# Placement of the second attention's weight loads within the sync engine's load stream of the expert phase

A Trainium2 kernel in raw Bass, reviewed for correctness before it was run.

## The reference

~~~python
import numpy as np
import jax
import jax.numpy as jnp
def _softmax(x, axis=-1):
    return jax.nn.softmax(x, axis=axis)
def _gelu(x):
    return jax.nn.gelu(x, approximate=True)
def _silu(x):
    return jax.nn.silu(x)
def _sigmoid(x):
    return jax.nn.sigmoid(x)
def _layernorm(x, axis=-1, eps=1e-05):
    m = jnp.mean(x, axis=axis, keepdims=True)
    v = jnp.var(x, axis=axis, keepdims=True)
    return (x - m) / jnp.sqrt(v + eps)
def _scatter_add(tgt, idx, src, axis=0):
    return tgt.at[idx].add(src)
def _segment_sum(src, seg, n):
    return jax.ops.segment_sum(src, seg, n)
kernel_name = 'mk_recurrent_d2_jaxref_r8_273d60'
def setup_inputs(seed: int=0):
    np.random.seed(seed)
    _w = jnp.asarray
    def _L0_attn_setup():
        import jax, jax.numpy as jnp
        import numpy as np
        NUM_HEADS = 16
        HEAD_DIM = 64
        D_MODEL = 128
        B, L = (8, 512)
        def _relative_position_encoding(seq_len, dim):
            positions = jnp.arange(seq_len, dtype=jnp.float32)[:, None]
            div_term = jnp.exp(jnp.arange(0, dim, 2, dtype=jnp.float32) * -(np.log(10000.0) / dim))
            ang = positions * div_term
            pe = jnp.zeros((seq_len, dim), dtype=jnp.float32)
            pe = pe.at[:, 0::2].set(jnp.sin(ang))
            pe = pe.at[:, 1::2].set(jnp.cos(ang))
            return pe
        key = jax.random.key(seed)
        k1, k2, k3 = jax.random.split(key, 3)
        x = jax.random.normal(k1, (B, L, D_MODEL), dtype=jnp.float32)
        w_qkv = jax.random.normal(k2, (D_MODEL, 3 * NUM_HEADS * HEAD_DIM), dtype=jnp.float32) * (1.0 / np.sqrt(D_MODEL))
        b_qkv = jnp.zeros((3 * NUM_HEADS * HEAD_DIM,), dtype=jnp.float32)
        w_out = jax.random.normal(k3, (NUM_HEADS * HEAD_DIM, D_MODEL), dtype=jnp.float32) * (1.0 / np.sqrt(NUM_HEADS * HEAD_DIM))
        b_out = jnp.zeros((D_MODEL,), dtype=jnp.float32)
        return {'x': x, 'w_qkv': w_qkv, 'b_qkv': b_qkv, 'w_out': w_out, 'b_out': b_out}
    _L0_attn_in = _L0_attn_setup()
    def _L0_ffn_setup():
        import jax, jax.numpy as jnp
        import numpy as np
        B, S, H, I, E, TOPK, KS = (4, 512, 128, 64, 16, 2, 3)
        key = jax.random.key(seed)
        ks = jax.random.split(key, 9)
        sc = 0.02
        return {'hidden_states': jax.random.normal(ks[0], (B, S, H), dtype=jnp.float32), 'router_w': jax.random.normal(ks[1], (H, E), dtype=jnp.float32) * sc, 'router_bias': jnp.zeros((E,), dtype=jnp.float32), 'expert_gate_w': jax.random.normal(ks[2], (E - 1, H, I), dtype=jnp.float32) * sc, 'expert_up_w': jax.random.normal(ks[3], (E - 1, H, I), dtype=jnp.float32) * sc, 'expert_down_w': jax.random.normal(ks[4], (E - 1, I, H), dtype=jnp.float32) * sc, 'conv_w': jax.random.normal(ks[5], (I, H, KS), dtype=jnp.float32) * sc, 'shared_up_w': jax.random.normal(ks[6], (H, I), dtype=jnp.float32) * sc, 'shared_down_w': jax.random.normal(ks[7], (I, H), dtype=jnp.float32) * sc}
    _L0_ffn_in = _L0_ffn_setup()
    def _L1_attn_setup():
        import jax, jax.numpy as jnp
        import numpy as np
        DIM = 128
        HEADS = 16
        DIM_HEAD = 64
        DIM_INNER = HEADS * DIM_HEAD
        def rms_norm(x, gamma):
            eps = 1e-12
            norm = jnp.maximum(jnp.linalg.norm(x, axis=-1, keepdims=True), eps)
            return x / norm * x.shape[-1] ** 0.5 * (gamma + 1.0)
        key = jax.random.key(seed)
        k1, k2, k3 = jax.random.split(key, 3)
        x = jax.random.normal(k1, (2, 256, DIM), dtype=jnp.float32)
        gamma = jnp.zeros((DIM,), dtype=jnp.float32)
        w_qkv = jax.random.normal(k2, (DIM, DIM_INNER * 3), dtype=jnp.float32) * DIM ** (-0.5)
        w_out = jax.random.normal(k3, (DIM_INNER, DIM), dtype=jnp.float32) * DIM_INNER ** (-0.5)
        return {'x': x, 'gamma': gamma, 'w_qkv': w_qkv, 'w_out': w_out}
    _L1_attn_in = _L1_attn_setup()
    def _L1_ffn_setup():
        import jax, jax.numpy as jnp
        import numpy as np
        D_IN, D_HID = (128, 512)
        def _ternary(key, shape):
            return jax.random.randint(key, shape, -1, 2).astype(jnp.float32)
        def _tlin(x, w, s):
            return jnp.einsum('bsi,oi->bso', x, w) * s
        key = jax.random.key(seed)
        ks = jax.random.split(key, 12)
        inv = lambda fan: 1.0 / np.sqrt(fan).astype(np.float32)
        return {'x': jax.random.normal(ks[0], (4, 256, D_IN), dtype=jnp.float32), 'w1_w': _ternary(ks[1], (D_HID, D_IN)), 'w1_s': jax.random.uniform(ks[2], (D_HID,), dtype=jnp.float32) * inv(D_IN), 'w2_w': _ternary(ks[3], (D_HID, D_IN)), 'w2_s': jax.random.uniform(ks[4], (D_HID,), dtype=jnp.float32) * inv(D_IN), 'h1_w': _ternary(ks[5], (D_HID, D_HID)), 'h1_s': jax.random.uniform(ks[6], (D_HID,), dtype=jnp.float32) * inv(D_HID), 'h2_w': _ternary(ks[7], (D_HID, D_HID)), 'h2_s': jax.random.uniform(ks[8], (D_HID,), dtype=jnp.float32) * inv(D_HID), 'w3_w': _ternary(ks[9], (D_IN, D_HID)), 'w3_s': jax.random.uniform(ks[10], (D_IN,), dtype=jnp.float32) * inv(D_HID)}
    _L1_ffn_in = _L1_ffn_setup()
    _d = {'L0_attn_x': _L0_attn_in['x'], 'L0_attn_w_qkv': _L0_attn_in['w_qkv'], 'L0_attn_b_qkv': _L0_attn_in['b_qkv'], 'L0_attn_w_out': _L0_attn_in['w_out'], 'L0_attn_b_out': _L0_attn_in['b_out'], 'L0_ffn_router_w': _L0_ffn_in['router_w'], 'L0_ffn_router_bias': _L0_ffn_in['router_bias'], 'L0_ffn_expert_gate_w': _L0_ffn_in['expert_gate_w'], 'L0_ffn_expert_up_w': _L0_ffn_in['expert_up_w'], 'L0_ffn_expert_down_w': _L0_ffn_in['expert_down_w'], 'L0_ffn_conv_w': _L0_ffn_in['conv_w'], 'L0_ffn_shared_up_w': _L0_ffn_in['shared_up_w'], 'L0_ffn_shared_down_w': _L0_ffn_in['shared_down_w'], 'L1_attn_gamma': _L1_attn_in['gamma'], 'L1_attn_w_qkv': _L1_attn_in['w_qkv'], 'L1_attn_w_out': _L1_attn_in['w_out'], 'L1_ffn_w1_w': _L1_ffn_in['w1_w'], 'L1_ffn_w1_s': _L1_ffn_in['w1_s'], 'L1_ffn_w2_w': _L1_ffn_in['w2_w'], 'L1_ffn_w2_s': _L1_ffn_in['w2_s'], 'L1_ffn_h1_w': _L1_ffn_in['h1_w'], 'L1_ffn_h1_s': _L1_ffn_in['h1_s'], 'L1_ffn_h2_w': _L1_ffn_in['h2_w'], 'L1_ffn_h2_s': _L1_ffn_in['h2_s'], 'L1_ffn_w3_w': _L1_ffn_in['w3_w'], 'L1_ffn_w3_s': _L1_ffn_in['w3_s']}
    _x0 = _d['L0_attn_x']
    _d['L0_attn_x'] = jax.random.normal(jax.random.fold_in(jax.random.key(seed), 1), (2, 1024, 128), dtype=_x0.dtype)
    del _x0
    return _d
def reference(L0_attn_x, L0_attn_w_qkv, L0_attn_b_qkv, L0_attn_w_out, L0_attn_b_out, L0_ffn_router_w, L0_ffn_router_bias, L0_ffn_expert_gate_w, L0_ffn_expert_up_w, L0_ffn_expert_down_w, L0_ffn_conv_w, L0_ffn_shared_up_w, L0_ffn_shared_down_w, L1_attn_gamma, L1_attn_w_qkv, L1_attn_w_out, L1_ffn_w1_w, L1_ffn_w1_s, L1_ffn_w2_w, L1_ffn_w2_s, L1_ffn_h1_w, L1_ffn_h1_s, L1_ffn_h2_w, L1_ffn_h2_s, L1_ffn_w3_w, L1_ffn_w3_s):
    def _L0_attn_ref(x, w_qkv, b_qkv, w_out, b_out):
        import jax, jax.numpy as jnp
        import numpy as np
        NUM_HEADS = 16
        HEAD_DIM = 64
        D_MODEL = 128
        B, L = (8, 512)
        def _relative_position_encoding(seq_len, dim):
            positions = jnp.arange(seq_len, dtype=jnp.float32)[:, None]
            div_term = jnp.exp(jnp.arange(0, dim, 2, dtype=jnp.float32) * -(np.log(10000.0) / dim))
            ang = positions * div_term
            pe = jnp.zeros((seq_len, dim), dtype=jnp.float32)
            pe = pe.at[:, 0::2].set(jnp.sin(ang))
            pe = pe.at[:, 1::2].set(jnp.cos(ang))
            return pe
        Bq, Lq, _ = x.shape
        qkv = x @ w_qkv + b_qkv
        qkv = qkv.reshape(Bq, Lq, NUM_HEADS, 3 * HEAD_DIM)
        q, k, v = jnp.split(qkv, 3, axis=-1)
        pos_enc = _relative_position_encoding(Lq, HEAD_DIM)
        k = k + pos_enc[None, :, None, :]
        scale = jnp.sqrt(jnp.float32(HEAD_DIM))
        attn = jnp.einsum('blhd,bl gd->blhg'.replace(' ', ''), q, k) / scale
        attn = jax.nn.softmax(attn, axis=-1)
        out = jnp.einsum('blhg,blgd->blhd', attn, v)
        out = out.reshape(Bq, Lq, NUM_HEADS * HEAD_DIM)
        return out @ w_out + b_out
    def _L0_ffn_ref(hidden_states, router_w, router_bias, expert_gate_w, expert_up_w, expert_down_w, conv_w, shared_up_w, shared_down_w):
        import jax, jax.numpy as jnp
        import numpy as np
        B, S, H, I, E, TOPK, KS = (4, 512, 128, 64, 16, 2, 3)
        b, s, h = hidden_states.shape
        flat = hidden_states.reshape(b * s, h)
        logits = (flat @ router_w).astype(jnp.float32) + router_bias
        probs = jax.nn.softmax(logits, axis=-1)
        top_w, top_i = jax.lax.top_k(probs, TOPK)
        norm_w = top_w / (jnp.sum(top_w, axis=-1, keepdims=True) + 1e-06)
        norm_w = norm_w.astype(hidden_states.dtype)
        combine = jnp.sum(jax.nn.one_hot(top_i, E, dtype=norm_w.dtype) * norm_w[..., None], axis=1)
        routed = combine[:, E - 1:E] * flat
        for e in range(E - 1):
            y = jax.nn.silu(flat @ expert_gate_w[e]) * (flat @ expert_up_w[e]) @ expert_down_w[e]
            routed = routed + combine[:, e:e + 1] * y
        routed = routed.reshape(b, s, h)
        x_ncw = jnp.transpose(hidden_states, (0, 2, 1))
        gate = jax.lax.conv_general_dilated(x_ncw, conv_w, window_strides=(1,), padding=[(KS - 1, 0)], dimension_numbers=('NCW', 'OIW', 'NCW'))
        gate = jnp.transpose(gate, (0, 2, 1))
        shared = jax.nn.silu(gate) * (hidden_states @ shared_up_w) @ shared_down_w
        return shared + routed
    def _L1_attn_ref(x, gamma, w_qkv, w_out):
        import jax, jax.numpy as jnp
        import numpy as np
        DIM = 128
        HEADS = 16
        DIM_HEAD = 64
        DIM_INNER = HEADS * DIM_HEAD
        def rms_norm(x, gamma):
            eps = 1e-12
            norm = jnp.maximum(jnp.linalg.norm(x, axis=-1, keepdims=True), eps)
            return x / norm * x.shape[-1] ** 0.5 * (gamma + 1.0)
        b, n, _ = x.shape
        scale = DIM_HEAD ** (-0.5)
        xn = rms_norm(x, gamma)
        qkv = xn @ w_qkv
        qkv = qkv.reshape(b, n, 3, HEADS, DIM_HEAD)
        qkv = jnp.transpose(qkv, (2, 0, 3, 1, 4))
        q, k, v = (qkv[0], qkv[1], qkv[2])
        q = q * scale
        sim = jnp.einsum('bhid,bhjd->bhij', q, k)
        attn = jax.nn.softmax(sim, axis=-1)
        out = jnp.einsum('bhij,bhjd->bhid', attn, v)
        out = jnp.transpose(out, (0, 2, 1, 3)).reshape(b, n, DIM_INNER)
        return out @ w_out
    def _L1_ffn_ref(x, w1_w, w1_s, w2_w, w2_s, h1_w, h1_s, h2_w, h2_s, w3_w, w3_s):
        import jax, jax.numpy as jnp
        import numpy as np
        D_IN, D_HID = (128, 512)
        def _ternary(key, shape):
            return jax.random.randint(key, shape, -1, 2).astype(jnp.float32)
        def _tlin(x, w, s):
            return jnp.einsum('bsi,oi->bso', x, w) * s
        h = jax.nn.silu(_tlin(x, w1_w, w1_s)) * _tlin(x, w2_w, w2_s)
        h = jax.nn.gelu(_tlin(h, h1_w, h1_s), approximate=False)
        h = jax.nn.gelu(_tlin(h, h2_w, h2_s), approximate=False)
        return _tlin(h, w3_w, w3_s)
    x = L0_attn_x
    xn = _layernorm(x, axis=-1)
    s = _L0_attn_ref(xn, L0_attn_w_qkv, L0_attn_b_qkv, L0_attn_w_out, L0_attn_b_out)
    g = _silu(_L0_ffn_ref(xn, L0_ffn_router_w, L0_ffn_router_bias, L0_ffn_expert_gate_w, L0_ffn_expert_up_w, L0_ffn_expert_down_w, L0_ffn_conv_w, L0_ffn_shared_up_w, L0_ffn_shared_down_w))
    x = x + s * g
    xn = _layernorm(x, axis=-1)
    s = _L1_attn_ref(xn, L1_attn_gamma, L1_attn_w_qkv, L1_attn_w_out)
    g = _silu(_L1_ffn_ref(xn, L1_ffn_w1_w, L1_ffn_w1_s, L1_ffn_w2_w, L1_ffn_w2_s, L1_ffn_h1_w, L1_ffn_h1_s, L1_ffn_h2_w, L1_ffn_h2_s, L1_ffn_w3_w, L1_ffn_w3_s))
    x = x + s * g
    return x
_drawn_inputs = setup_inputs
def setup_inputs(seed=0):
    import zlib
    import numpy as np
    out = dict(_drawn_inputs(seed))
    spreads = {'L0_attn_b_qkv': (0.0, 0.1),
     'L0_attn_b_out': (0.0, 0.1),
     'L0_ffn_router_bias': (0.0, 0.1),
     'L1_attn_gamma': (0.0, 0.1)}
    factors = {}
    for name, (base, spread) in spreads.items():
        noise = np.random.default_rng([zlib.crc32(name.encode()), seed]).standard_normal(out[name].shape)
        drawn = base * np.exp(spread * noise) if base else spread * noise
        out[name] = jnp.asarray(drawn.astype(out[name].dtype))
    for name, factor in factors.items():
        out[name] = (out[name] * factor).astype(out[name].dtype)
    return out
~~~

## The kernel before

This version deadlocked:

~~~text
DeadlockException: Deadlock detected!
simulate(): machine quiescent with 8 timeline(s) still parked — deadlock:
  core 0 I-11650: parked on SemWait { wait: SyncWait { sync_type: semaphore, id: 206, ant_name: Some("s_whi1"), wait_mode: sem_ge_imm, wait_value: Some(1), wait_reg: None }, receive_overhead_ns: 7 }
  core 0 I-11652: parked on DeviceAcquire { device: Engine { engine: DVE, component: WAIT_STAGE }, role: OTHER, parts: DeviceParts { mask: 65535, mode: 0 } }
  core 0 I-13938: parked on SemWait { wait: SyncWait { sync_type: semaphore, id: 171, ant_name: Some("s_hhi"), wait_mode: sem_ge_imm, wait_value: Some(9), wait_reg: None }, receive_overhead_ns: 35 }
  core 0 I-13940: parked on DeviceAcquire { device: Engine { engine: Pool, component: WAIT_STAGE }, role: OTHER, parts: DeviceParts { mask: 65535, mode: 0 } }
  core 0 I-2863: parked on SemWait { wait: SyncWait { sync_type: semaphore, id: 180, ant_name: Some("s_sum"), wait_mode: sem_ge_imm, wait_value: Some(1), wait_reg: None }, receive_overhead_ns: 12 }
  core 0 I-398: parked on SemWait { wait: SyncWait { sync_type: semaphore, id: 170, ant_name: Some("s_h"), wait_mode: sem_ge_imm, wait_value: Some(10), wait_reg: None }, receive_overhead_ns: 0 }
  core 0 I-9120: parked on SemWait { wait: SyncWait { sync_type: semaphore, id: 204, ant_name: Some("s_w1"), wait_mode: sem_ge_imm, wait_value: Some(128), wait_reg: None }, receive_overhead_ns: 8 }
[cut]
~~~

Parts that the change does not touch are left out, as marked.

~~~python
import math
from contextlib import ExitStack
import concourse.bass as bass
from concourse import mybir
F32 = mybir.dt.float32
F32R = mybir.dt.float32r
ACT = mybir.ActivationFunctionType
ALU = mybir.AluOpType
AX_X = mybir.AxisListType.X
P = 128
SEQS, LEN = 2, 1024
TOKENS = SEQS * LEN
CH = 512
CHUNKS = TOKENS // CH
HALVES = LEN // CH
HEADS, HD = 16, 64
PAIRS = HEADS // 2
STEPS = SEQS * PAIRS
KT = LEN // P
TT = CH // P
EXPERTS = 16
EPAIRS = EXPERTS // 2
HALO = 2
HID = 512
HT = HID // P
MOE_W = {"wg": EPAIRS * P, "wu": EPAIRS * P, "wd": EPAIRS * P, "wc": HALO * P}
HEAD_W = {"wo": (PAIRS, P), "bq": (2, PAIRS), "bk": (HEADS,), "pos": (LEN,), "mask_h": (P,), "mask_g": (P,)}
MLP_W = {"m1": (1, HID), "m2": (1, HID), "h1": (HT, HID), "h2": (HT, HID), "m3": (HT, P)}
LOWEST = -3.0e38
LN_EPS = 1e-5
RMS_EPS = 1e-12
SCALE = HD ** -0.5
CW = 128
LO = 32
KB = 1024
W_QK = 2 * P
W_V = W_QK + P
class Place:
    def __init__(self, nc, ctx, tag=""):
        self.nc, self.ctx, self.tag = nc, ctx, tag
    def sb(self, name, shape, dt=F32):
        return self.ctx.enter_context(self.nc.sbuf_tensor(self.tag + name, shape, dt))
    def ps(self, name, shape):
        return self.ctx.enter_context(self.nc.psum_tensor(self.tag + name, shape, F32))
    def sem(self, name):
        return self.ctx.enter_context(self.nc.semaphore(self.tag + name))
    def banks(self, *tiles):
        with ExitStack() as ctx:
            return [ctx.enter_context(self.nc.psum_tensor(n, shape, F32)) for n, shape in tiles]
# ... lines 50 to 74 left out
def first_norm(nc, c, a, x, xn, eps, weights_t, moe_raw, moe_w, w, room, at, banks,
               s_oc):
    s = Const()
    SENT = 8
    ALL = TOKENS // P
# ... lines 80 to 105 left out
    ORDER = [half + seq * HALVES for half in range(HALVES) for seq in range(SEQS)]
    E = slice(0, EXPERTS)
    SPLIT = (1, 3, 5, 7, 9, 11, 13, 14)
    PARTS = len(SPLIT)
    ROUTE = {n: i + 1 for i, n in enumerate(("sh0", "sh", "sm", "rsm", "pr", "m8", "m8b", "rep", "two", "two_eps",
                                             "rtwo", "wt", "cw"))}
    REPLACED, LARGEST = [range(0, 5), range(5, 9), range(9, 13), range(13, 16)], [range(0, 8), range(8, 12), range(12, 16)]
    MEAN, VAR, SPREAD, LOGITS, TURNED = {0: (2, 3)}, 1, {2: 2, 3: 3}, 4, {11: 0, 12: 1, 13: 2, 14: 3}
# ... lines 114 to 118 left out
    PIECE = (slice(0, P), slice(P, CH))
    TILES = (slice(0, 1), slice(1, TT))
# ... lines 121 to 172 left out
    def tensor_first_var(pe, p):
        pe.wait_ge(s_sq, p + 1)
        for seq in range(SEQS):
            for t in range(TT)[TILES[p]]:
                mm = pe.matmul(two_banks[p][:, seq, t:t + 1], squares[:, seq, tile(t)], c.mean[:, 0:1],
                               start=True, stop=True)
        mm.then_inc(s_var, 1)
    def tensor_first_spread(pe, p):
        pe.wait_ge(s_rs, p + 1)
        for seq in range(SEQS):
            for t in range(TT)[TILES[p]]:
                mm = pe.transpose(two_banks[p][:, seq, tile(t)], inverse[:, seq, t:t + 1].to_broadcast([P, P]),
                                  c.ident[:, :])
# ... lines 186 to 263 left out
    def scalar_first_root(act, p):
        act.wait_ge(s_var, p + 1)
        act.activation(norm[:, :, TILES[p]], two_banks[p][:, :, TILES[p]], ACT.Sqrt, bias=eps[:, :]).then_inc(s_sd, 1)
    def scalar(act, i):
        if i in MEAN:
# ... lines 269 to 292 left out
    def vector_inverse(dve, p):
        dve.wait_ge(s_sd, p + 1)
        dve.reciprocal(inverse[:, :, TILES[p]], norm[:, :, TILES[p]]).then_inc(s_rs, 1)
    def vector_first_norm(dve, p):
        dve.wait_ge(s_spread, p + 1)
# ... lines 298 to 371 left out
    def gpsimd(pool, i):
# ... lines 373 to 375 left out
        if i not in SPLIT:
            return
        j = SPLIT.index(i)
        if j == 0:
            pool.wait_ge(s_raw, 16 * len(moe_raw))
# ... lines 381 to 399 left out
def head_attention(nc, c, xn, w, f, room, at, banks, s_oc):
    s = Const()
    BLK = 128
    BLOCKS = LEN // BLK
    GROUPS, G = 8, 8
    FEW = G // 2
    TURN = GROUPS * G
    TURNS = LEN // TURN
    UNIT = 4
    QU = HEADS // UNIT
    UNITS = 3 * QU
# ... lines 411 to 436 left out
    s_score, s_mul, s_red, s_wide, s_o = (at.sem(n) for n in ("s_score", "s_mul", "s_red", "s_wide", "s_o"))
    s_top, s_sub, s_ex, s_sum, s_rec, s_prob, s_pt, s_ptc, s_y, s_yc = (
        at.sem(n) for n in ("s_top", "s_sub", "s_ex", "s_sum", "s_rec", "s_prob", "s_pt", "s_ptc", "s_y", "s_yc"))
    def rows(seq):
        return slice(HD * seq, HD * seq + HD)
# ... lines 442 to 461 left out
    FIRST, EACH = 2 * QU, UNITS // 2
# ... lines 463 to 531 left out
    def tensor_out(pe, n, r, part):
        if part == 0:
# ... lines 534 to 540 left out
            if n >= 1 and r == 1:
                pe.wait_ge(s_yc, n)
            if n == 0 and r == 1:
                pe.wait_ge(f.s_cen, CHUNKS)
# ... lines 545 to 728 left out
    def scalar_y(act, n):
        act.wait_ge(s_y, n + 1)
        tokens = c.y[:, :].rearrange("r (s b o g t) -> r s b o g t", s=SEQS, t=G, g=GROUPS, o=BLK // TURN)
        act.activation(tokens[:, :, n // 2, n % 2, :, :].rearrange("r s g t -> r t s g"),
                       y_ps.rearrange("r s n -> r (s n)").rearrange("r (t s g) -> r t s g", s=SEQS, t=G),
                       ACT.Copy).then_inc(s_yc, 1)
    def scalar(act, i):
        if i >= 1:
# ... lines 737 to 827 left out
    s.scalar_exp, s.scalar_out, s.scalar_turned, s.scalar_y = scalar_exp, scalar_out, scalar_turned, scalar_y
    s.s_mul, s.s_ptc, s.s_oc, s.s_yc = s_mul, s_ptc, s_oc, s_yc
    return s
def experts(nc, c, f, head, x, xn, xr, xr_hi, xr_lo, eps, weights_t, moe_w, w_rows, w_tiles, at, only, keep):
# ... lines 832 to 837 left out
    RING = 4
# ... lines 839 to 854 left out
    ALL = CHUNKS * EPAIRS
    LAST = CHUNKS - 1
    NORMS = ("sum", "gate", "gated", "new", "mean", "cen", "sq", "var", "sd", "rs", "spread", "xn",
             "rsq", "rvar", "rsd", "rclip", "rrs", "rspread", "xr", "xr_hi", "xr_lo")
    NORMS_AT = ((), (0, 1), (1, 4), (4, 6), (6, 10), (10, 12), (12, 17), (17, 19))
    FIRST = ("sq", "rsq")
    ROOTS = ("sd", "rsd")
# ... lines 862 to 865 left out
    EACH, TILES = EPAIRS + 1, len(w_tiles)
    ITEMS = CHUNKS * EACH
    def item(n):
        return n // EPAIRS * EACH + n % EPAIRS
    def w_tile(i):
        return w_tiles[i % TILES][:, :]
    def load_done(engine, i):
        engine.wait_ge(s_wload[i % 2], 32 * (i // 2 + 1))
    def sync_store(sp, k):
        sp.wait_ge(f.s_wt, k + 1)
        sp.dma_start(w_rows[k], weights_t[0:LO, k, :]).then_inc(s_wstore, 16)
    def sync_load(sp, i):
        k, e = i // EACH, i % EACH
        if e == 0:
# ... lines 880 to 882 left out
        if i == 2:
            sp.wait_ge(head.s_vo, head.VALUES)
        if i >= TILES:
            k_was, e_was = (i - TILES) // EACH, (i - TILES) % EACH
            if e_was < EPAIRS:
                sp.wait_ge(s_h, k_was * EPAIRS + e_was + 1)
# ... lines 889 to 931 left out
    def scalar_norm(act, kn, name):
        if name == "gate":
            if kn == 0:
                act.wait_ge(head.s_yc, head.TURNS)
            elif kn < LAST:
                act.wait_ge(s_xr, kn)
# ... lines 938 to 1073 left out
                scalar_norm(act, kn, name)
    def vector_x(dve):
        dve.wait_ge(s_xhi, 1)
        dve.tensor_tensor(x_lo[0][:, :], xn[:, 0, :], x_hi[0][:, :].bitcast(F32), ALU.subtract).then_inc(s_xlo, 1)
    def vector(dve, n):
        k, e = n // EPAIRS, n % EPAIRS
        if n == 0:
            dve.wait_ge(f.s_cols, 16)
            dve.tensor_scalar(gcol[:, :], c.cols[:, 1:2], 1.0, float(P) ** 0.5, ALU.add, ALU.mult).then_inc(s_gcol, 1)
        dve.wait_ge(s_u, n + 1)
        dve.wait_ge(s_sg, n + 1)
        dve.tensor_tensor(su[n % 2][:, :], sg[n % 2][:, :], u_ps[n % 2], ALU.mult).then_inc(s_su, 1)
        if n >= RING:
            dve.wait_ge(s_hlo, n - RING + 1)
        load_done(dve, item(n))
        dve.wait_ge(s_su, n + 1)
        dve.tensor_tensor(h[n % RING][:, :], su[n % 2][:, :], w_tile(item(n)), ALU.mult).then_inc(s_h, 1)
        if e == EPAIRS - 1:
            if k:
                dve.wait_ge(s_sum, k)
            load_done(dve, k * EACH + EPAIRS)
            dve.tensor_tensor(own[:, :], xn[:, k, now], w_tile(k * EACH + EPAIRS), ALU.mult).then_inc(s_own, 1)
        kn, names = norms(n)
        for name in names:
            vector_norm(dve, kn, name)
        if parts(n) is not None:
            vector_norm(dve, parts(n), "xr_lo")
    def gpsimd_xr_lo(pool, kn):
        pool.wait_ge(s_xrlo, kn)
        pool.wait_ge(s_xrhi, kn + 1)
        pool.tensor_tensor(xr_lo[:, kn, :], xr[:, kn, :], xr_hi[:, kn, :].bitcast(F32), ALU.subtract).then_inc(s_xrlo, 1)
    def gpsimd(pool, n):
        k, e = n // EPAIRS, n % EPAIRS
        t = n - 1
        if 0 <= t < ALL:
            r = t % RING
            if t >= RING:
                pool.wait_ge(s_y, t - RING + 1)
            pool.wait_ge(s_hhi, t + 1)
            pool.tensor_tensor(h_lo[r][:, :], h[r][:, :], h_hi[r][:, :].bitcast(F32), ALU.subtract).then_inc(s_hlo, 1)
        if e == 3 and k + 1 < CHUNKS:
            pool.wait_ge(s_xhi, k + 2)
            pool.tensor_tensor(x_lo[(k + 1) % 2][:, :], xn[:, k + 1, :], x_hi[(k + 1) % 2][:, :].bitcast(F32),
                               ALU.subtract).then_inc(s_xlo, 1)
    s.ALL, s.res = ALL, res
    s.tensor, s.scalar, s.vector, s.gpsimd = tensor, scalar, vector, gpsimd
    s.tensor_gates, s.tensor_down = tensor_gates, tensor_down
    s.sync_store, s.sync_load, s.ITEMS = sync_store, sync_load, ITEMS
    s.scalar_x, s.vector_x = scalar_x, vector_x
    s.tensor_norm, s.scalar_norm, s.vector_norm = tensor_norm, scalar_norm, vector_norm
    s.scalar_root_table, s.eps = scalar_root_table, eps
    s.gpsimd_xr_lo = gpsimd_xr_lo
    s.s_y, s.s_sum, s.s_own, s.s_h, s.s_sg, s.s_su = s_y, s_sum, s_own, s_h, s_sg, s_su
    s.s_gate, s.s_cen, s.s_sd, s.s_xn, s.s_rsd, s.s_xr, s.s_xrlo = s_gate, s_cen, s_sd, s_xn, s_rsd, s_xr, s_xrlo
    return s
def second_attention(nc, c, head, e, a, xr, xr_hi, xr_lo, early, pairs, late, at):
    s = Const()
    w_raw = early.sb("w_raw", [P, PAIRS, W_V])
    wo = early.sb("wo", [P, PAIRS, P])
    diag = early.sb("diag_all", [P, LEN])
    q_max = early.sb("q_max", [P, LEN], F32R)
    minus = early.sb("minus", [P, P], F32R)
    mx_part = early.sb("mx_part", [P, 2, KT, 2])
    mx_row = early.sb("mx_row", [P, 2, HD])
    w_hi, w_lo = (pairs.sb(n, [P, PAIRS, W_QK], F32R) for n in ("w_hi", "w_lo"))
    q_raw = e.res[:, :]
    TWO = 2 * P
    q_hi, q_lo, k_hi, d_hi = ([place.sb(n, [P, size], F32R) for place in (pairs, late)]
                              for n, size in (("q_hi", LEN), ("q_lo", LEN), ("k_hi", LEN), ("d_hi", LEN - TWO)))
    d_all, d_lo = [], []
    for place in (pairs, late):
        d_all.append(Region(nc, place.at).sb("d_all", [P, LEN]))
        d_lo.append(place.sb("d_lo", [P, LEN], F32R))
    k_all = early.sb("k_all", [P, LEN - TWO])
    v_cur = late.sb("v_cur", [P, 2, KT, P])
    RING = 6
    prob = late.sb("prob", [P, RING, 2, CH])
    acc = late.sb("acc", [P, HALVES, 2, CH])
    o_sum, rden, o_n = (late.sb(n, [P, HALVES, CH]) for n in ("o_sum", "rden", "o_n"))
    st_ps, mx_ps, o_ps, pj_ps = at.banks(("st_ps", [P, 2, 2, CH]), ("mx_ps", [P, 2, CH]), ("o_ps", [P, CH]),
                                         ("pj_ps", [P, CH]))
    s_fill, s_rowfill, s_w, s_wo, s_whi, s_wlo = (
        at.sem(n) for n in ("s_fill", "s_rowfill", "s_w1", "s_wo", "s_whi1", "s_wlo"))
    s_pj, s_first = at.sem("s_pj"), at.sem("s_first")
    s_st, s_exp, s_acc, s_pv = (at.sem(n) for n in ("s_st", "s_exp", "s_acc", "s_pv"))
    s_mx, s_mxr, s_row, s_max = (at.sem(n) for n in ("s_mx", "s_mxr", "s_row", "s_max"))
    s_v, s_den, s_osum, s_rcp, s_on, s_out = (
        at.sem(n) for n in ("s_v", "s_den", "s_osum", "s_rcp", "s_on", "s_out"))
    s_qhi, s_lo, s_khi, s_kall, s_d = (at.sem(n) for n in ("s_qhi", "s_lo", "s_khi", "s_kall", "s_d"))
    s_qraw = at.sem("s_qraw")
    s_dhi, s_dlo = (at.sem(n) for n in ("s_dhi", "s_dlo"))
    BATCHES = 8
    ADDS = 14
    RCPS = 4
    INVERT = {6: (0, 0, 0), 7: (0, 1, 0), 0: (0, 2, -1), 1: (0, 3, -1),
              2: (1, 0, -1), 3: (1, 1, -1), 4: (1, 2, -1), 5: (1, 3, -1)}
    QK = (("qk", 1, 0), ("qk", 0, 0), ("qk", 0, 1), ("qk", 1, 1))
    SLOT_CUT = 12
    BEFORE = (QK[0], QK[1], QK[2], ("tr", 1), QK[3], ("v", 0), ("v", 1), ("tr", 0))
    AFTER = {1: ("den", 1), 3: ("out", 0), 5: ("den", 0), 7: ("out", 1)}
    AHEAD = {**{u: 1 for u in QK}, ("v", 0): 1, ("v", 1): 1, ("tr", 0): 1, ("tr", 1): 0, ("den", 0): 0,
             ("den", 1): -1, ("out", 0): -1, ("out", 1): -1}
    MX = [(i, keys) for first in (0, TT) for keys in range(2) for i in range(first, first + TT)]
    LAST = CHUNKS - 1
    NORMS_AT = {(0, 0): ("mean",), (0, 1): ("cen", "sq"), (0, 2): ("var", "sd"), (0, 3): ("rs", "spread"),
                (0, 4): ("xn", "rsq", "rvar", "rsd"), (0, 6): ("rclip", "rrs"), (0, 7): ("rspread",),
                (1, 0): ("xr",), (1, 1): ("xr_hi",)}
    XR_LO_AT = 2, KT
    ROOTS = ("sd", "rsd")
# ... lines 1183 to 1189 left out
        return (q, AFTER[b]) if 0 <= q < STEPS else None
    def maximum(m, b, second):
        n = 2 * (BATCHES * m + b + 5) + second - 1
        return (n // 16, n % 16) if 0 <= n < 16 * STEPS else None
    def maxima_there(m, b):
        if not three(m, b):
            return None
        q, n = maximum(m, b, 1)
        return q, ("max", n)
    def unit_there(m, b):
        return None if three(m, b) else before(m, b)
    def norm_at(m, b):
        return [(LAST, ("norm", n)) for n in NORMS_AT.get((m, b), ()) if n in ("mean", "var", "spread", "rvar", "rspread")]
    def three(m, b):
        return m >= 1 and b % (BATCHES // 2) != 0 and BATCHES * m + b < BATCHES * (STEPS - 1) + 3
    def batch_of(q, n):
        return divmod((16 * q + n + 1) // 2 - 5, BATCHES)
    def second_there(q, n):
        return n % 2 == 0 and three(*batch_of(q, n))
    def apart(q, n):
        return three(*batch_of(q, n))
    first_out, all_out, count = {}, {}, 0
    for q in range(STEPS):
        for n in range(16):
            first_out[q, n] = count + 1
            count += 2 if apart(q, n) else 1
            all_out[q, n] = count
    MXR_END = count
    def aside(q, u):
        if u not in BEFORE:
            return False
        b = BEFORE.index(u)
        return three(q - AHEAD[u], b)
    turns = [(0, QK[3]), (0, ("v", 0)), (0, ("v", 1)), (0, QK[2]), (0, ("tr", 0))]
    turns += [u for m in range(STEPS + 1) for b in range(BATCHES)
              for u in [before(m, b), after(m, b)] + norm_at(m, b) if u]
    pj_uses = turns[:4]
    pj_uses += [u for m in range(STEPS + 1) for b in range(BATCHES)
                for u in [maxima_there(m, b), unit_there(m, b), after(m, b)] + norm_at(m, b) if u and u[1] != ("norm", "mean")]
    turn_of = {turn: n for n, turn in enumerate(pj_uses)}
    count_of = {turn: n + 1 for n, turn in enumerate([t for t in turns if t[1][0] != "norm"])}
    def half_of(half):
        return slice(half * CH, half * CH + CH)
    def rows(h):
        return slice(HD * h, HD * h + HD)
    def chunk(q, half):
        return q // PAIRS * HALVES + half
    def sync(sp):
        sp.wait_ge(head.s_yc, head.TURNS)
        for p in range(PAIRS):
            sp.dma_start(w_raw[:, p, :], a["w1"][p, :, :]).then_inc(s_w, 16)
        sp.wait_ge(s_fill, 1)
        sp.dma_start(diag[0:KT, :], a["diag"]).then_inc(s_wo, 16)
        sp.dma_start(diag[HD:HD + KT, :], a["diag"]).then_inc(s_wo, 16)
        for p in range(PAIRS):
            sp.dma_start(wo[:, p, :], a["wo1"][p, :, :]).then_inc(s_wo, 16)
    def bank_free(pe, turn):
        if turn == 0:
            pe.wait_ge(e.s_xr, LAST)
            return
        unit_out(pe, *pj_uses[turn - 1])
    def unit_out(pe, q, u):
        if u[0] == "max":
            pe.wait_ge(s_mxr, all_out[q, u[1]])
        elif u[0] == "qk":
            _, t, half = u
            if t and q == 0:
                pe.wait_ge(s_kall, half + 1)
            else:
                pe.wait_ge(s_d if t else s_lo, 2 * q + half + 1)
        elif u[0] == "tr":
            pe.wait_ge(s_max, 2 * q + u[1] + 1)
        elif u[0] == "v":
            pe.wait_ge(s_v, 2 * q + u[1] + 1)
        elif u[0] == "den":
            pe.wait_ge(s_den, 2 * q + u[1] + 1)
        elif u[0] == "out":
            pe.wait_ge(s_out, 2 * q + u[1] + 1)
        elif u[1] == "var":
            pe.wait_ge(e.s_sd, CHUNKS)
        elif u[1] == "spread":
            pe.wait_ge(e.s_xn, CHUNKS)
        elif u[1] == "rvar":
            pe.wait_ge(e.s_rsd, CHUNKS)
        else:
            pe.wait_ge(e.s_xr, CHUNKS)
    def tensor_unit(pe, q, u):
        p = q % PAIRS
        to = unit_bank(q, u)
        if (q, u) == (0, QK[0]):
            pe.wait_ge(e.s_sg, e.ALL - 1)
        elif (q, u) == (0, QK[1]):
            pe.wait_ge(e.s_su, e.ALL - 1)
        elif (q, u) == (0, ("tr", 0)):
            pe.wait_ge(s_row, 1)
        elif aside(q, u):
            pe.wait_ge(s_mxr, all_out[maximum(q - AHEAD[u], BEFORE.index(u), 0)])
        else:
            bank_free(pe, turn_of[q, u])
# ... lines 1289 to 1298 left out
        elif u[0] == "v":
            for i in range(TT):
                for h in range(2):
                    mm = pe.matmul(to[rows(h), tile(i)], xr[:, chunk(q, u[1]), i * P + h * HD:i * P + h * HD + HD],
                                   w_raw[:, p, W_QK:W_V], start=True, stop=True, skip_group_check=True)
        elif u[0] == "tr":
            pe.wait_ge(s_row, 2 * q + u[1] + 1)
# ... lines 1306 to 1453 left out
    def scalar_split(act, p):
        act.wait_ge(s_w, 16 * PAIRS)
        act.activation(w_hi[:, p, :], w_raw[:, p, 0:W_QK], ACT.Copy).then_inc(s_whi, 1)
    def unit_bank(q, u):
        if q == 0 and u in QK[:2]:
            return st_ps[:, 0, QK.index(u), :]
        if (q, u) == (0, ("tr", 0)):
            return st_ps[:, 0, 0, :]
        return mx_ps[:, 1, :] if aside(q, u) else pj_ps[:, :]
    def scalar_unit(act, q, u):
        if u[0] == "qk":
# ... lines 1465 to 1467 left out
            if q == 0 and u in QK[:2]:
                act.wait_ge(s_first, QK.index(u) + 1)
            else:
                act.wait_ge(s_pj, count_of[q, u])
# ... lines 1472 to 1542 left out
    def vector_start(dve):
        dve.wait_ge(head.s_yc, head.TURNS)
        dve.memset(mx_row[:, :, :], 0.0).then_inc(s_rowfill, 1)
        dve.memset(mx_part[:, :, :, :], 0.0).then_inc(s_rowfill, 1)
    def vector_split(dve, p):
        dve.wait_ge(s_whi, p + 1)
        dve.tensor_tensor(w_lo[:, p, :], w_raw[:, p, 0:W_QK], w_hi[:, p, :].bitcast(F32), ALU.subtract).then_inc(s_wlo, 1)
    def vector_low(dve, q, u):
        _, t, half = u
# ... lines 1552 to 1636 left out
            vector_maxima(dve, *second)
        if at_b and at_b[1][0] == "tr":
            vector_spread_max(dve, *at_b)
        if at_b and at_b[1][0] == "qk":
            vector_low(dve, *at_b)
        if b == 1 and m >= 1:
            vector_normalize(dve, m - 1, 0)
        if b == 5 and m >= 1:
            vector_normalize(dve, m - 1, 1)
    def gpsimd_start(pool):
        pool.wait_ge(head.s_yc, head.TURNS)
        pool.memset(diag[:, :], 0.0).then_inc(s_fill, 1)
        pool.memset(minus[:, :].bitcast(F32), -1.0).then_inc(s_fill, 1)
    def gpsimd_begin(pool):
        pool.wait_ge(s_kall, 1)
        pool.tensor_tensor(d_lo[0][:, 0:TWO], k_all[:, 0:TWO], k_hi[0][:, 0:TWO].bitcast(F32), ALU.subtract)
        pool.tensor_tensor(d_all[0][:, TWO:CH], k_all[:, TWO:CH], k_all[:, 0:TWO], ALU.subtract).then_inc(s_d, 1)
        pool.wait_ge(s_kall, 2)
        pool.tensor_tensor(d_all[0][:, CH:LEN - TWO], k_all[:, CH:], k_all[:, TWO:CH], ALU.subtract)
        pool.tensor_tensor(d_all[0][:, LEN - TWO:], d_all[0][:, LEN - TWO:], k_all[:, CH:], ALU.subtract).then_inc(s_d, 1)
        pool.wait_ge(s_qraw, 1)
        pool.tensor_tensor(q_lo[0][:, 0:CH], q_raw, q_hi[0][:, 0:CH].bitcast(F32), ALU.subtract).then_inc(s_lo, 1)
        gpsimd_cut(pool, 0)
    def gpsimd_cut(pool, q):
        pool.wait_ge(s_dhi, q + 1)
        pool.tensor_tensor(d_lo[q % 2][:, TWO:], d_all[q % 2][:, TWO:], d_hi[q % 2][:, :].bitcast(F32), ALU.subtract)\
            .then_inc(s_dlo, 1)
    def gpsimd(pool, m, slot):
        half, j = slot // KT, slot % KT
        if slot == SLOT_CUT and m + 1 < STEPS:
            gpsimd_cut(pool, m + 1)
        if (m, slot) == XR_LO_AT:
            e.gpsimd_xr_lo(pool, LAST)
        if j == 0:
            return
        new, total = prob[:, (16 * m + slot) % RING, :, :], acc[:, half, :, :]
        if j == 1:
            old = prob[:, (16 * m + slot - 1) % RING, :, :]
            if m:
                pool.wait_ge(s_pj, count_of[m - 1, ("den", half)])
        else:
            old = total
            pool.wait_ge(s_acc, ADDS * m + 7 * half + j - 1)
        pool.wait_ge(s_exp, 16 * m + slot + 1)
        pool.tensor_tensor(total, old, new, ALU.add).then_inc(s_acc, 1)
    s.BATCHES = BATCHES
    s.sync, s.tensor, s.scalar, s.vector, s.gpsimd = sync, tensor, scalar, vector, gpsimd
    s.tensor_begin, s.scalar_begin, s.vector_begin = tensor_begin, scalar_begin, vector_begin
    s.vector_start, s.gpsimd_start, s.gpsimd_begin = vector_start, gpsimd_start, gpsimd_begin
    s.scalar_split, s.vector_split = scalar_split, vector_split
    s.s_pj, s.s_st, s.s_exp, s.s_mxr, s.s_pv, s.s_acc = s_pj, s_st, s_exp, s_mxr, s_pv, s_acc
    s.s_osum, s.s_out = s_osum, s_out
    s.V_END, s.V_HALF = count_of[STEPS - 1, ("v", 1)], count_of[PAIRS - 1, ("v", 1)]
    s.ADDS_END, s.MXR_END = ADDS * STEPS, MXR_END
    return s
def last_network(nc, c, e, t2, a, x, xn, out, raw, at, token_places, weight_place, pair_place, raw_place, late_place):
    s = Const()
    w_hi = {"h1": [token_places[i // 2][0].sb(f"h1_hi{i}", [P, HID], F32R) for i in range(HT)],
            "h2": [token_places[i // 2][1].sb(f"h2_hi{i}", [P, HID], F32R) for i in range(HT)],
            "m1": [token_places[2][0].sb("m1_hi0", [P, HID], F32R)], "m2": [token_places[2][0].sb("m2_hi0", [P, HID], F32R)],
            "m3": [token_places[2][1].sb(f"m3_hi{i}", [P, P], F32R) for i in range(HT)]}
    w_lo = {n: weight_place.sb(n + "_lo", list(t.shape), F32R) for n, t in raw.items()}
    x_hi, x_lo = (pair_place.sb(n, [P, CH], F32R) for n in ("x_hi", "x_lo"))
    RING = 3
    whole = [late_place.sb(f"whole{i}", [P, CH]) for i in range(RING)]
    act_hi, act_lo = ([[place.sb(f"act{i}{m}{part}", [P, CH], F32R) for m in range(HT)]
                       for i, place in enumerate((first, late_place, late_place))]
                      for part, first in (("hi", pair_place), ("lo", raw_place)))
    sg = [raw_place.sb(f"sgm{i}", [P, CH]) for i in range(2)]
    gate, res, fin = (late_place.sb(n, [P, CH]) for n in ("gate_m", "res_m", "fin"))
    idle = c.idle
    BANKS = 7
    bank = at.banks(*((f"bank{i}", [P, CH]) for i in range(BANKS + 1)))
    s_raw, s_hi_w, s_lo_w, s_lo_v = at.sem("s_raw2"), at.sem("s_hi_w"), at.sem("s_lo_w"), at.sem("s_lo_v")
    s_full = [at.sem(f"s_full{i}") for i in range(BANKS)]
    s_sg, s_t, s_a, s_hi, s_hi_a, s_lo = (at.sem(n) for n in ("s_sgm", "s_t", "s_a", "s_him", "s_hi_a", "s_lom"))
    s_xhi, s_xlo, s_last, s_gate, s_mul, s_fin, s_store = (
        at.sem(n) for n in ("s_xhim", "s_xlom", "s_last", "s_gatem", "s_mul", "s_fin", "s_store"))
    tiles = [(n, t) for n in ("m1", "m2", "h1", "h2", "m3") for t in range(raw[n].shape[1])]
    cut_by = {n: max(i for i, (of, _) in enumerate(tiles) if of == n) + 1 for n in raw}
    EARLY = cut_by["h1"]
    USES = 2 * HT + 2 * HT
    WHOLES = 3 * HT
    def use(k, layer, m, second=0):
        n = k * USES + (2 * m + second if layer == 0 else 2 * HT + (layer - 1) * HT + m)
        return n % BANKS, n // BANKS
    def used(n):
        k, n = n // USES, n % USES
        if n < 2 * HT:
            return k, 0, n // 2, n % 2
        return k, 1 + (n - 2 * HT) // HT, n % HT, 0
    def whole_no(k, layer, m):
        return k * WHOLES + layer * HT + m
    def col(n, m):
        return c.cols[:, 2 + n * HT + m:3 + n * HT + m]
# ... lines 1732 to 1786 left out
    PARTS = [[slice(0, CH)]] * (CHUNKS - 1) + [[slice(0, CH // 2), slice(CH // 2, CH)]]
# ... lines 1788 to 1899 left out
    def vector_last(dve, k):
        for i, of in enumerate(PARTS[k]):
# ... lines 1902 to 1907 left out
            dve.tensor_tensor(fin[:, of], x[:, k, of], res[:, of], ALU.add).then_inc(s_fin, 1)
    s.TILES, s.EARLY = len(tiles), EARLY
    s.sync_raw, s.sync_out = sync_raw, sync_out
    s.tensor_first, s.tensor_hidden, s.tensor_last = tensor_first, tensor_hidden, tensor_last
# ... lines 1912 to 1916 left out
def two_layers(nc, a, out):
    with ExitStack() as ctx:
# ... lines 1919 to 1927 left out
        eps = at.sb("eps", [P, 1])
        c.idle = at.sb("idle", [P, 1])
        XR = nc.sbuf_base
        xr = at.sb("xr", [P, CHUNKS, CH])
        xr_hi, xr_lo = (at.sb(n, [P, CHUNKS, CH], F32R) for n in ("xr_hi", "xr_lo"))
        room = Region(nc, XR)
        w = Const()
        w.wq, w.wkv = room.sb("head_wq", [P, HEADS, HD]), room.sb("head_wkv", [P, HEADS, P])
        w.wv_hi = room.sb("head_wv_hi", [P, HEADS, HD], F32R)
        w.wkv_lo = Region(nc, XR + 4 * KB).sb("head_wkv_lo", [P, HEADS, P], F32R)
        w.bv = room.sb("head_bv", [P, HEADS, HD])
        w.xv_hi, w.xv_lo = (room.sb(n, [P, 2, SEQS, P], F32R) for n in ("head_xv_hi", "head_xv_lo"))
        w.v_rows = nc.dram_tensor("v_rows", (LEN // P, P, SEQS * HEADS * HD), F32, kind="Internal").ap()
        FIRST = nc.sbuf_base
        room = Region(nc, FIRST)
        weights_t = room.sb("weights_t", [CW, CHUNKS, CH])
        moe_w, moe_raw = {}, {}
        for n, size in MOE_W.items():
            hi, start = room.sb(f"{n}_hi", [P, size], F32R), room.at
            moe_w[n] = hi, room.sb(f"{n}_lo", [P, size], F32R)
            moe_raw[n] = Region(nc, start).sb(f"{n}_raw", [P, size])
        w_tiles = [room.sb(f"w_tile{i}", [P, CH]) for i in range(2)]
        w_tiles += [Region(nc, XR + 8 * KB * i + 6 * KB).sb(f"w_tile{2 + i}", [P, CH]) for i in range(3)]
        w_rows = nc.dram_tensor("w_rows", (CHUNKS, LO, CH), F32, kind="Internal").ap()
        HEAD = room.at
        room = Region(nc, HEAD, "ha_")
        banks, = at.banks(("ha_banks", [P, 8, CH]))
        s_oc = at.sem("ha_s_oc")
        first = first_norm(nc, c, a, x, xn, eps, weights_t, moe_raw, moe_w, w, room, at,
                           banks, s_oc)
        head = head_attention(nc, c, xn, w, first, room, Place(nc, ctx, "ha_"), banks, s_oc)
        w.wo, w.bq, w.bk, w.pos, w.mask_h, w.mask_g = (room.sb("head_" + n, [P, *size]) for n, size in HEAD_W.items())
        only = Region(nc, HEAD)
        keep = Region(nc, HEAD + 41 * KB)
        pairs = Region(nc, HEAD + 56 * KB)
        early = Region(nc, HEAD + 91 * KB)
        late = Region(nc, FIRST)
        e = experts(nc, c, first, head, x, xn, xr, xr_hi, xr_lo, eps, weights_t, moe_w, w_rows, w_tiles, at, only, keep)
        t2 = second_attention(nc, c, head, e, a, xr, xr_hi, xr_lo, early, pairs, late, at)
        behind = Region(nc, late.at)
        raw = {n: behind.sb(f"{n}_w", [P, of, size]) for n, (of, size) in MLP_W.items()}
        WEIGHTS = late.at
        token_places = [[Region(nc, XR + 8 * KB * i + 4 * KB * half) for half in range(2)] for i in range(3)]
        end = last_network(nc, c, e, t2, a, x, xn, out, raw, at, token_places, Region(nc, WEIGHTS), Region(nc, HEAD + 56 * KB),
                           Region(nc, HEAD + 91 * KB), Region(nc, FIRST))
        BATCHES, TURNS = t2.BATCHES, head.TURNS
        STARTED = 4
        SPLIT = 8
        END = STEPS - 1
        SPLIT_END = 4
        def splits_at(m, b):
            if m == END:
                return [end.EARLY + 2 * b, end.EARLY + 2 * b + 1] if b < SPLIT_END else []
            return [m - PAIRS] if b == 4 and 0 <= m - PAIRS < end.EARLY else []
        with nc.Block() as block:
            @block.sync
            def _(sp):
                first.sync(sp)
                for n in range(TURNS):
                    if n % 2 == 0:
                        head.sync_values(sp, n // 2)
                    head.sync_turn(sp, n)
                    if n == TURNS - 3:
                        e.sync_store(sp, 0)
                        e.sync_store(sp, 1)
                    if n == TURNS - 2:
                        e.sync_load(sp, 0)
                        e.sync_load(sp, 1)
                e.sync_store(sp, 2)
                e.sync_store(sp, 3)
                for i in range(2, e.ITEMS):
                    e.sync_load(sp, i)
                t2.sync(sp)
                end.sync_raw(sp)
                end.sync_out(sp)
            @block.tensor
            def _(pe):
                first.tensor_begin(pe)
                head.tensor_begin(pe)
                for i in range(TURNS - 1):
                    head.tensor(pe, i)
                head.tensor_scores(pe, TURNS - 1, 0)
                head.tensor_scores(pe, TURNS - 1, 1)
                head.tensor_outs(pe, TURNS - 3, 0)
                e.tensor_gates(pe, 0)
                head.tensor_outs(pe, TURNS - 3, 1)
                e.tensor_gates(pe, 1)
                head.tensor_turn(pe, TURNS - 2)
                head.tensor_y(pe, TURNS - 3)
                head.tensor_outs(pe, TURNS - 2, 0)
                head.tensor_turn(pe, TURNS - 1)
                e.tensor_gates(pe, 2)
                head.tensor_outs(pe, TURNS - 2, 1)
                head.tensor_y(pe, TURNS - 2)
                head.tensor_outs(pe, TURNS - 1, 0)
                head.tensor_outs(pe, TURNS - 1, 1)
                e.tensor_down(pe, 2)
                head.tensor_y(pe, TURNS - 1)
                for n in range(3, e.ALL):
                    e.tensor(pe, n)
                t2.tensor_begin(pe)
                for m in range(STEPS):
                    for b in range(BATCHES):
                        t2.tensor(pe, m, b)
                t2.tensor(pe, STEPS, 0)
                for m in range(HT):
                    end.tensor_first(pe, 0, m)
                t2.tensor(pe, STEPS, 1)
                end.tensor_hidden(pe, 0, 1, 0)
                end.tensor_hidden(pe, 0, 1, 1)
                t2.tensor(pe, STEPS, 3)
                end.tensor_hidden(pe, 0, 1, 2)
                end.tensor_hidden(pe, 0, 1, 3)
                end.tensor_hidden(pe, 0, 2, 0)
                t2.tensor(pe, STEPS, 7)
                for k in range(CHUNKS):
                    if k:
                        for m in range(HT):
                            end.tensor_first(pe, k, m)
                        end.tensor_last(pe, k - 1)
# ... lines 2048 to 2149 left out
            def _(pool):
# ... lines 2151 to 2163 left out
                for m in range(STEPS):
                    for slot in range(16):
                        t2.gpsimd(pool, m, slot)
                        if m < END and slot % 2:
                            for i in splits_at(m, slot // 2):
                                end.gpsimd_split(pool, i)
                for i in range(end.TILES - HT, end.TILES):
                    end.gpsimd_split(pool, i)
def kernel(**inputs):
# ... lines 2173 to 2185 left out
    w = i["L1_attn_w_qkv"].reshape(P, 3, HEADS, HD)
    a["w1"] = np.zeros((PAIRS, P, W_V), f)
    for p in range(PAIRS):
        for n in range(2):
            for h in range(2):
                at = n * P + h * HD
                a["w1"][p, :, at:at + HD] = w[:, n, 2 * p + h]
        a["w1"][p, :, W_QK:] = w[:, 2, 2 * p:2 * p + 2].reshape(P, P)
    a["wo1"] = i["L1_attn_w_out"].reshape(PAIRS, P, P)
    a["rw"] = i["L0_ffn_router_w"]
    a["rb"] = np.tile(i["L0_ffn_router_bias"], (P, TT))
# ... lines 2197 to 2205 left out
    cols = [i["L0_attn_b_out"][:, None], i["L1_attn_gamma"][:, None]]
    for n in ("w1", "w2", "h1", "h2"):
        cols.append(i[f"L1_ffn_{n}_s"].reshape(HT, P).T)
    cols += [i["L1_ffn_w3_s"][:, None], np.zeros((P, 1), f)]
# ... lines 2210 to 2232 left out
    for n, v in a.items():
        v = np.ascontiguousarray(v)
        arrays[f"in_{n}"] = v
        args[n] = nc.dram_tensor(f"in_{n}", v.shape, mybir.dt.from_np(v.dtype), kind="ExternalInput").ap()
    out = nc.dram_tensor("out", (P, TOKENS), F32, kind="ExternalOutput").ap()
# ... lines 2238 to 2241 left out
~~~

## The change

The second attention splits its q/k weights into high and low parts on the scalar and vector engines while the expert phase is still running. The change brings the eight `w1` loads into `sync_weights`, two pairs per call. It issues them between the expert tile loads numbered `TILES + 1` to `TILES + 4`, after the first attention has released the space. The raw weights are then in SBUF before the first split needs them, and the expert tile loads keep flowing around them.

~~~diff
--- before.py
+++ after.py
@@ -1117,9 +1117,9 @@
                                ALU.subtract).then_inc(s_xlo, 1)
     s.ALL, s.res = ALL, res
     s.tensor, s.scalar, s.vector, s.gpsimd = tensor, scalar, vector, gpsimd
     s.tensor_gates, s.tensor_down = tensor_gates, tensor_down
-    s.sync_store, s.sync_load, s.ITEMS = sync_store, sync_load, ITEMS
+    s.sync_store, s.sync_load, s.ITEMS, s.TILES = sync_store, sync_load, ITEMS, TILES
     s.scalar_x, s.vector_x = scalar_x, vector_x
     s.tensor_norm, s.scalar_norm, s.vector_norm = tensor_norm, scalar_norm, vector_norm
     s.scalar_root_table, s.eps = scalar_root_table, eps
     s.gpsimd_xr_lo = gpsimd_xr_lo
@@ -1233,12 +1233,14 @@
     def rows(h):
         return slice(HD * h, HD * h + HD)
     def chunk(q, half):
         return q // PAIRS * HALVES + half
+    def sync_weights(sp, n):
+        if n == 0:
+            sp.wait_ge(head.s_yc, head.TURNS)
+        for p in (2 * n, 2 * n + 1):
+            sp.dma_start(w_raw[:, p, :], a["w1"][p, :, :]).then_inc(s_w, 16)
     def sync(sp):
-        sp.wait_ge(head.s_yc, head.TURNS)
-        for p in range(PAIRS):
-            sp.dma_start(w_raw[:, p, :], a["w1"][p, :, :]).then_inc(s_w, 16)
         sp.wait_ge(s_fill, 1)
         sp.dma_start(diag[0:KT, :], a["diag"]).then_inc(s_wo, 16)
         sp.dma_start(diag[HD:HD + KT, :], a["diag"]).then_inc(s_wo, 16)
         for p in range(PAIRS):
@@ -1680,8 +1682,9 @@
         pool.wait_ge(s_exp, 16 * m + slot + 1)
         pool.tensor_tensor(total, old, new, ALU.add).then_inc(s_acc, 1)
     s.BATCHES = BATCHES
     s.sync, s.tensor, s.scalar, s.vector, s.gpsimd = sync, tensor, scalar, vector, gpsimd
+    s.sync_weights = sync_weights
     s.tensor_begin, s.scalar_begin, s.vector_begin = tensor_begin, scalar_begin, vector_begin
     s.vector_start, s.gpsimd_start, s.gpsimd_begin = vector_start, gpsimd_start, gpsimd_begin
     s.scalar_split, s.vector_split = scalar_split, vector_split
     s.s_pj, s.s_st, s.s_exp, s.s_mxr, s.s_pv, s.s_acc = s_pj, s_st, s_exp, s_mxr, s_pv, s_acc
@@ -1971,8 +1974,9 @@
         end = last_network(nc, c, e, t2, a, x, xn, out, raw, at, token_places, Region(nc, WEIGHTS), Region(nc, HEAD + 56 * KB),
                            Region(nc, HEAD + 91 * KB), Region(nc, FIRST))
         BATCHES, TURNS = t2.BATCHES, head.TURNS
         STARTED = 4
+        LOADS = range(e.TILES + 1, e.TILES + 5)
         SPLIT = 8
         END = STEPS - 1
         SPLIT_END = 4
         def splits_at(m, b):
@@ -1996,8 +2000,10 @@
                 e.sync_store(sp, 2)
                 e.sync_store(sp, 3)
                 for i in range(2, e.ITEMS):
                     e.sync_load(sp, i)
+                    if i in LOADS:
+                        t2.sync_weights(sp, LOADS.index(i))
                 t2.sync(sp)
                 end.sync_raw(sp)
                 end.sync_out(sp)
             @block.tensor
~~~

## The check

The check is the build for the chip, then a run in the instruction-level simulator with its race detector on. The run must end, and the outputs must be finite and agree with the reference within bounds. The ways it can end:

A. it passes
B. a data race: two accesses to the same memory (SBUF, PSUM or DRAM) that nothing orders, a PSUM bank conflict among them
C. a semaphore race: a wait that different increments can meet, or an increment or clear that is not ordered with a wait and can change what the wait sees
D. deadlock or hang: instructions wait on each other for ever, whether the build finds the cycle, the simulator stops, or the run times out
E. NaN or inf turns up in an output or on the way
F. wrong values: finite, but they differ from the reference by more than the check allows
G. a read of memory that was never written or still holds another tile's data, or an access out of bounds
H. the build refuses the kernel: no space, an operand or instruction that the hardware rules do not allow, or a check of the builder such as low-precision accumulation
I. the chip stops the program with an error

## The review, before the run

**What held the earlier version.** The parked waits form one cycle.
- The scalar engine waits for `s_w1` ≥ 128 in `scalar_split(0)`.
- The `w1` loads stood behind every `e.sync_load`.
- SP was parked on `s_h` ≥ 10. That is load 15, since i − 5 = 10 gives k_was = 1, e_was = 1 and the wait 1·8 + 1 + 1.
- `s_h` stops at 9 because the vector engine waits on `s_whi1` ≥ 1 in `vector_split(0)`.

**New SP order.** `TILES` is `len(w_tiles)` = 2 + 3 = 5, so `LOADS` is 6..9 and `LOADS.index(i)` is 0..3. `sync_weights` issues pairs (0,1), (2,3), (4,5), (6,7). All eight are issued once, and 8·16 = 128 meets `act.wait_ge(s_w, 16 * PAIRS)` exactly. No partial value of `s_w` is waited on in the code shown, so DMAs sharing the semaphore do no harm.

**Does SP reach the last weight load before split 0?** Loads 6, 7, 8 and 9 wait for `s_h` ≥ 2, 3, 4 and 5. The parked state had `s_h` = 9 and `s_hhi` below 9, so the splits begin after item 8. `s_h` = 5 needs only tiles 0..4. Load 9 opens chunk 1 and has a hidden wait, probably on the row store; all four stores are issued before load 2. The cycle is cut.

**New blocking wait.** `sp.wait_ge(head.s_yc, head.TURNS)` now stands between loads 6 and 7, with `TURNS` = 1024/64 = 16. It would deadlock if `scalar_y(15)` needed tile 7. On PE, `head.tensor_y(pe, TURNS - 1)` precedes `for n in range(3, e.ALL)`, so that result needs only early expert items, and tiles 0..6 are already issued. The scalar engine's own order is hidden, but it would have to put `scalar_y(15)` behind about item 7 to close a cycle. `STARTED = 4` speaks against that.

**Later splits.** Split p runs after item 8 + p on both engines. The vector engine waits for `s_whi` ≥ p + 1, and the scalar engine needs nothing more from SP. Neither engine waits on the other's later item.

**SBUF reuse.** `w_raw` is 8·384·4 = 12 KB at HEAD + 91..103 KB. Before, it was written after nearly all expert work; now it may land right after the first attention.
- The guard is the same `s_yc` wait, which follows the last `tensor_y` and so the transposes, probabilities and value loads that feed it.
- `gpsimd_start` and `vector_start` write the same `early` region behind the same wait.
- Experts use `only` from HEAD and `keep` from HEAD + 41 KB, with `pairs` starting at 56 KB. `keep` stays live beside `pairs` during the last chunk's norm, so it should fit below 56 KB.
- `w_hi` and `w_lo` (8 KB each, HEAD + 56..72 KB) are ordered behind `s_w`, hence behind `s_yc`.

**Readers of `w_raw`.** The scalar split waits for all 128. The vector split waits on `s_whi`, which follows it. PE's "v" unit reads columns `W_QK:W_V` much later, after units that need the split weights. Nothing rewrites `w_raw` before that.

**Expert tiles.** The `s_wload` increments and the order of tile loads are unchanged; the weight DMAs use another semaphore. Extra traffic can only delay tiles, and `load_done` still guards them.

**Remaining SP work.** `sync` keeps its `s_fill` wait and the `diag` and `wo` loads. `s_wo` still gets the same increments, and `diag` is still loaded after its memset.

**Shapes, names, numerics.** `s.TILES` is exported from `experts`, and `end.TILES` is a separate object. DMA slices and arithmetic are unchanged.

**Least trust:** the early `s_yc` wait on SP, together with the reuse of first-attention space while experts run. Both depend on engine orders and allocations not shown.

A 0.73, B 0.09, C 0.03, D 0.09, E 0.01, F 0.02, G 0.02, H 0.01, I 0.00

Forecast: A

## The result

The version passed the check. It also gave the right result on a Trainium2 chip.

## Why

**The two runs bracket the change.** The earlier version stopped in a deadlock. The new one differs only in where SP issues the eight `w1` loads and the `s_yc` wait before them, and it passed. So the position of those loads decided the outcome.

**The cycle before, in code order.**
- On SP, the `w1` loads stood in `t2.sync(sp)`, behind the whole loop of `e.sync_load`. SP parked there on `s_h` ≥ 10. By `sp.wait_ge(s_h, k_was * EPAIRS + e_was + 1)` with five tiles and nine loads per chunk, that is load 15: 15 − 5 = 10, so `k_was` = 1 and `e_was` = 1.
- Load 14 stands before it on SP and waits for `s_h` ≥ 9. SP had passed it, so `s_h` stood at exactly 9 and items 0 to 8 had made their `h`.
- On the vector engine, `dve.wait_ge(s_whi, p + 1)` was parked at 1, which is split 0. With `s_h` at 9, the tenth `s_h` increment lies behind that wait.
- The `s_whi` increment lies in `scalar_split`, behind `act.wait_ge(s_w, 16 * PAIRS)`, where the dump shows a wait for 128.
- SP therefore waited for the vector engine, the vector engine for the scalar engine, and the scalar engine for loads that SP had not reached.

**Why the new order cuts it.** `LOADS` is 6 to 9. Loads 6, 7, 8 and 9 wait for `s_h` ≥ 2, 3, 4 and 5. All of these values come from items before item 8, and the earlier run reached 9 before the vector engine parked at split 0. The last weight pair is thus issued without any progress past a split. A range that put a pair behind load 15 would have closed the same cycle again; this was not run. Load 14 is the last one whose `s_h` wait was met in the earlier run.

**The count.** Four calls of two loads at 16 each give 8 · 16 = 128, which `scalar_split` requires. One call fewer would leave 96 and park the scalar engine; this was not run. All eight loads share `s_w`, so an intermediate value could not say which pair has landed. The Trainium skill's "DMA: Bandwidth & Descriptors" gives the rule that only the full increment means the data is there, and the code waits for the full total.

**The wait that moved forward.** `sp.wait_ge(head.s_yc, head.TURNS)` now stands between loads 6 and 7, so tiles 7 and later depend on the end of the first attention. On PE, `head.tensor_y(pe, TURNS - 1)` stands after `e.tensor_down(pe, 2)` and before the loop from `e.tensor(pe, 3)`. The last `y` follows some early expert work, whose tiles must be issued first. Tiles 0 to 6 are. Calls placed before the tiles that this work needs would have been in danger; this was not run.

**Reuse of space.** `w_raw` takes 8 · 384 · 4 bytes, 12 KB, from HEAD + 91 KB, where HEAD is the base from which the first attention's region is also laid out. The `s_yc` wait before the first pair covers all eight, because SP issues them in order after it. The race detector found nothing in the run. The explicit `s_yc` guard is the same, but the writes come earlier and no longer stand behind the waits of the later expert loads.

**Not settled.** The full engine orders on the scalar and vector engines, and the exact extent of the first attention's and the experts' buffers near HEAD + 91 KB, are not printed. For these, the pass is the evidence, not a line of code. No run tried another range, so the margin of 6 to 9 on either side is reasoned from the dump and the code, and nothing shows whether the choice costs or saves time.

## On a chip

A simulator pass leaves open how the weight and tile DMAs interleave on real queues; the skill page on DMA says that completion is not first-in first-out per issuing engine. For the weights the code answers this by waiting for the total of all eight loads, `16 * PAIRS`. The tile loads share two semaphores among five buffers and wait for a running count, `32 * (i // 2 + 1)`. The same page warns that a later DMA in flight on the same semaphore can fill such a count early; whether `sync_load` waits for load i − 2 before it issues load i is not in the printed lines. The reported chip run gave the right result, though one run does not cover every timing.

## The review in hindsight

The forecast of A was right. The deciding step was the comparison in "Does SP reach the last weight load before split 0?": load 9 needs `s_h` ≥ 5, while split 0 lies behind `s_h` = 9. It also checked the moved `s_yc` wait against the PE order, the one wait that the change newly puts in front of tile loads.

Some supports were thinner than they read. "The parked state had `s_h` = 9" was stated without its proof; the proof is that load 14 waits for 9 and stands before the parked load 15 on SP. "Split p runs after item 8 + p on both engines" goes beyond the dump, which places split 0 alone, behind the ninth `s_h` on the vector engine, and shows `s_hhi` still short of 9 at that point. That `keep` "should fit below 56 KB" was an estimate. None of these changed the result.

## What to carry to other kernels

When a load is moved within an in-order engine's stream, read the parked waits of the deadlock as bounds on the semaphore values and check that every wait now standing before the load is met without the load's own consumer. Then check the other direction: a wait that moves forward with the load holds back everything behind it, so list what its producer still needs from that same stream. When several DMAs share a semaphore, count the increments and wait for the total of every DMA that can be in flight on it, unless the issuing engine waits for the counted DMAs, itself or through a signal from an engine that has waited for them, before it issues a later one; without such a wait, a running count can be met early by a later DMA on the same semaphore.
